# Row-maximum pass of the global attention spread over all 25 key chunks, running up to two query blocks ahead

A Trainium2 kernel in raw Bass, reviewed for correctness before it was run.

## The reference

~~~python
import numpy as np
import jax
import jax.numpy as jnp
def _softmax(x, axis=-1):
    return jax.nn.softmax(x, axis=axis)
def _gelu(x):
    return jax.nn.gelu(x, approximate=True)
def _silu(x):
    return jax.nn.silu(x)
def _sigmoid(x):
    return jax.nn.sigmoid(x)
def _layernorm(x, axis=-1, eps=1e-05):
    m = jnp.mean(x, axis=axis, keepdims=True)
    v = jnp.var(x, axis=axis, keepdims=True)
    return (x - m) / jnp.sqrt(v + eps)
def _scatter_add(tgt, idx, src, axis=0):
    return tgt.at[idx].add(src)
def _segment_sum(src, seg, n):
    return jax.ops.segment_sum(src, seg, n)
kernel_name = 'mk_conv_attn_hybrid_d2_conv_nchw512_r4_bd6749'
def setup_inputs(seed: int=0):
    np.random.seed(seed)
    _w = jnp.asarray
    def _rec_inputs():
        import jax
        import jax.numpy as jnp
        _gk = jax.random.key(seed)
        x = -0.0003957 + 1 * jax.random.normal(jax.random.fold_in(_gk, 1), (8, 128, 56, 56), jnp.float32)
        return x
    x = _rec_inputs()
    def _L0_conv_setup():
        import jax, jax.numpy as jnp
        import numpy as np
        KSZ = 7
        HEADS = 16
        DIM = 128
        key = jax.random.key(seed)
        k0, k1, k2, k3 = jax.random.split(key, 4)
        B, C, H, W = (8, DIM, 56, 56)
        x = jax.random.normal(k0, (B, C, H, W), jnp.float32)
        qkv_w = jax.random.normal(k1, (3 * C, C), jnp.float32) * 0.02
        rpb = jax.random.normal(k2, (HEADS, 2 * KSZ - 1, 2 * KSZ - 1), jnp.float32) * 0.02
        proj_w = jax.random.normal(k3, (C, C), jnp.float32) * 0.02
        proj_b = jnp.zeros((C,), jnp.float32)
        return {'x': x, 'qkv_w': qkv_w, 'rpb': rpb, 'proj_w': proj_w, 'proj_b': proj_b}
    _L0_conv_all = _L0_conv_setup()
    _L0_conv_in = {k: v for k, v in _L0_conv_all.items() if k in ('qkv_w', 'rpb', 'proj_w', 'proj_b')}
    del _L0_conv_all
    def _L1_attn_setup():
        import jax, jax.numpy as jnp
        import numpy as np
        EMBED_DIM = 128
        NUM_HEADS = 8
        HEAD_DIM = EMBED_DIM // NUM_HEADS
        def _split_heads(x, B, S):
            return x.reshape(B, S, NUM_HEADS, HEAD_DIM).transpose(0, 2, 1, 3)
        key = jax.random.key(seed)
        ks = jax.random.split(key, 6)
        B, S, D = (2, 1024, EMBED_DIM)
        scale = 1.0 / np.sqrt(D)
        inputs = jax.random.normal(ks[0], (B, S, D), dtype=jnp.float32)
        Wq = jax.random.normal(ks[1], (D, D), dtype=jnp.float32) * scale
        Wk = jax.random.normal(ks[2], (D, D), dtype=jnp.float32) * scale
        Wv = jax.random.normal(ks[3], (D, D), dtype=jnp.float32) * scale
        Wo = jax.random.normal(ks[4], (D, D), dtype=jnp.float32) * scale
        zeros = jnp.zeros((D,), dtype=jnp.float32)
        return {'inputs': inputs, 'Wq': Wq, 'bq': zeros, 'Wk': Wk, 'bk': zeros, 'Wv': Wv, 'bv': zeros, 'Wo': Wo, 'bo': zeros}
    _L1_attn_all = _L1_attn_setup()
    _L1_attn_in = {k: v for k, v in _L1_attn_all.items() if k in ('Wq', 'bq', 'Wk', 'bk', 'Wv', 'bv', 'Wo', 'bo')}
    del _L1_attn_all
    def _L1_ffn_setup():
        import jax, jax.numpy as jnp
        import numpy as np
        BLOCK = 16
        NF4_TABLE = jnp.array([-1.0, -0.6961928009986877, -0.5250730514526367, -0.39491748809814453, -0.28444138169288635, -0.18477343022823334, -0.09105003625154495, 0.0, 0.07958029955625534, 0.16093020141124725, 0.24611230194568634, 0.33791524171829224, 0.44070982933044434, 0.5626170039176941, 0.7229568362236023, 1.0], dtype=jnp.float32)
        def _dequant_nf4(qidx, scales):
            w = NF4_TABLE[qidx].reshape(-1, BLOCK) * scales[:, None]
            return w.reshape(qidx.shape)
        key = jax.random.key(seed)
        k1, k2, k3, k4 = jax.random.split(key, 4)
        x = jax.random.normal(k1, (4, 2048, 128), dtype=jnp.float32)
        qidx = jax.random.randint(k2, (128, 128), 0, 16, dtype=jnp.int32)
        scales = jax.random.uniform(k3, (1024,), dtype=jnp.float32)
        W = jax.random.normal(k4, (128, 128), dtype=jnp.float32) * (1.0 / np.sqrt(512.0))
        return {'x': x, 'qidx': qidx, 'scales': scales, 'W': W}
    _L1_ffn_all = _L1_ffn_setup()
    _L1_ffn_in = {k: v for k, v in _L1_ffn_all.items() if k in ('qidx', 'scales', 'W')}
    del _L1_ffn_all
    return {'x': x, 'L0_conv_qkv_w': _L0_conv_in['qkv_w'], 'L0_conv_rpb': _L0_conv_in['rpb'], 'L0_conv_proj_w': _L0_conv_in['proj_w'], 'L0_conv_proj_b': _L0_conv_in['proj_b'], 'L1_attn_Wq': _L1_attn_in['Wq'], 'L1_attn_bq': _L1_attn_in['bq'], 'L1_attn_Wk': _L1_attn_in['Wk'], 'L1_attn_bk': _L1_attn_in['bk'], 'L1_attn_Wv': _L1_attn_in['Wv'], 'L1_attn_bv': _L1_attn_in['bv'], 'L1_attn_Wo': _L1_attn_in['Wo'], 'L1_attn_bo': _L1_attn_in['bo'], 'L1_ffn_qidx': _L1_ffn_in['qidx'], 'L1_ffn_scales': _L1_ffn_in['scales'], 'L1_ffn_W': _L1_ffn_in['W']}
def reference(x, L0_conv_qkv_w, L0_conv_rpb, L0_conv_proj_w, L0_conv_proj_b, L1_attn_Wq, L1_attn_bq, L1_attn_Wk, L1_attn_bk, L1_attn_Wv, L1_attn_bv, L1_attn_Wo, L1_attn_bo, L1_ffn_qidx, L1_ffn_scales, L1_ffn_W):
    import jax
    import jax.numpy as jnp
    def _L0_conv_ref(x, qkv_w, rpb, proj_w, proj_b):
        import jax, jax.numpy as jnp
        import numpy as np
        KSZ = 7
        HEADS = 16
        DIM = 128
        B, C, H, W = x.shape
        h, d = (HEADS, C // HEADS)
        scale = d ** (-0.5)
        r = KSZ // 2
        xf = x.transpose(0, 2, 3, 1)
        qkv = (xf @ qkv_w.T).reshape(B, H, W, 3, h, d).transpose(3, 0, 4, 1, 2, 5)
        q, k, v = (qkv[0] * scale, qkv[1], qkv[2])
        si = jnp.clip(jnp.arange(H) - r, 0, H - KSZ)
        sj = jnp.clip(jnp.arange(W) - r, 0, W - KSZ)
        ii = jnp.arange(H)
        jj = jnp.arange(W)
        logits = []
        for a in range(KSZ):
            ka = jnp.take(k, si + a, axis=2)
            bias_i = rpb[:, si + a - ii + (KSZ - 1)]
            for c in range(KSZ):
                kac = jnp.take(ka, sj + c, axis=3)
                bj = sj + c - jj + (KSZ - 1)
                l = jnp.einsum('bhijd,bhijd->bhij', q, kac) + bias_i[:, :, bj][None]
                logits.append(l)
        logits = jnp.stack(logits, axis=-1)
        attn = jax.nn.softmax(logits, axis=-1)
        out = jnp.zeros_like(q)
        t = 0
        for a in range(KSZ):
            va = jnp.take(v, si + a, axis=2)
            for c in range(KSZ):
                vac = jnp.take(va, sj + c, axis=3)
                out = out + attn[..., t, None] * vac
                t += 1
        out = out.transpose(0, 2, 3, 1, 4).reshape(B, H, W, C)
        y = out @ proj_w.T + proj_b
        return y.transpose(0, 3, 1, 2)
    def _L1_attn_ref(inputs, Wq, bq, Wk, bk, Wv, bv, Wo, bo):
        import jax, jax.numpy as jnp
        import numpy as np
        EMBED_DIM = 128
        NUM_HEADS = 8
        HEAD_DIM = EMBED_DIM // NUM_HEADS
        def _split_heads(x, B, S):
            return x.reshape(B, S, NUM_HEADS, HEAD_DIM).transpose(0, 2, 1, 3)
        B, S, D = inputs.shape
        q = _split_heads(inputs @ Wq + bq, B, S)
        k = _split_heads(inputs @ Wk + bk, B, S)
        v = _split_heads(inputs @ Wv + bv, B, S)
        scale = 1.0 / jnp.sqrt(jnp.asarray(HEAD_DIM, dtype=inputs.dtype))
        scores = jnp.einsum('bhqd,bhkd->bhqk', q, k) * scale
        weights = jax.nn.softmax(scores, axis=-1)
        attn = jnp.einsum('bhqk,bhkd->bhqd', weights, v)
        attn = attn.transpose(0, 2, 1, 3).reshape(B, S, D)
        return attn @ Wo + bo
    def _L1_ffn_ref(x, qidx, scales, W):
        import jax, jax.numpy as jnp
        import numpy as np
        BLOCK = 16
        NF4_TABLE = jnp.array([-1.0, -0.6961928009986877, -0.5250730514526367, -0.39491748809814453, -0.28444138169288635, -0.18477343022823334, -0.09105003625154495, 0.0, 0.07958029955625534, 0.16093020141124725, 0.24611230194568634, 0.33791524171829224, 0.44070982933044434, 0.5626170039176941, 0.7229568362236023, 1.0], dtype=jnp.float32)
        def _dequant_nf4(qidx, scales):
            w = NF4_TABLE[qidx].reshape(-1, BLOCK) * scales[:, None]
            return w.reshape(qidx.shape)
        w_lora = _dequant_nf4(qidx, scales)
        y = jnp.einsum('bsd,od->bso', x, w_lora)
        out = jnp.einsum('bsd,od->bso', y, W)
        return out
    def _gn(v, G=32, eps=1e-05):
        B_, C_, H_, W_ = v.shape
        g = v.reshape(B_, G, C_ // G, H_, W_)
        m = jnp.mean(g, axis=(2, 3, 4), keepdims=True)
        s = jnp.var(g, axis=(2, 3, 4), keepdims=True)
        return ((g - m) / jnp.sqrt(s + eps)).reshape(v.shape)
    def _ln_c(v, eps=1e-06):
        m = jnp.mean(v, axis=1, keepdims=True)
        s = jnp.var(v, axis=1, keepdims=True)
        return (v - m) / jnp.sqrt(s + eps)
    def _ln_t(v, eps=1e-05):
        m = jnp.mean(v, axis=-1, keepdims=True)
        s = jnp.var(v, axis=-1, keepdims=True)
        return (v - m) / jnp.sqrt(s + eps)
    def _to_tokens(v):
        B_, C_, H_, W_ = v.shape
        return v.reshape(B_, C_, H_ * W_).transpose(0, 2, 1)
    def _from_tokens(t, like):
        B_, C_, H_, W_ = like.shape
        return t.transpose(0, 2, 1).reshape(B_, C_, H_, W_)
    x = x + _L0_conv_ref(_gn(x), L0_conv_qkv_w, L0_conv_rpb, L0_conv_proj_w, L0_conv_proj_b)
    t = _to_tokens(x)
    t = t + _L1_attn_ref(_ln_t(t), L1_attn_Wq, L1_attn_bq, L1_attn_Wk, L1_attn_bk, L1_attn_Wv, L1_attn_bv, L1_attn_Wo, L1_attn_bo)
    t = t + _L1_ffn_ref(_ln_t(t), L1_ffn_qidx, L1_ffn_scales, L1_ffn_W)
    x = _from_tokens(t, x)
    return x
_drawn_inputs = setup_inputs
def setup_inputs(seed=0):
    import zlib
    import numpy as np
    out = dict(_drawn_inputs(seed))
    spreads = {'L0_conv_proj_b': (0.0, 0.1),
     'L1_attn_bq': (0.0, 0.671),
     'L1_attn_bk': (0.0, 0.8),
     'L1_attn_bv': (0.0, 0.1),
     'L1_attn_bo': (0.0, 0.1)}
    factors = {'L0_conv_qkv_w': 7.764, 'L0_conv_rpb': 8.0, 'L0_conv_proj_w': 7.777}
    for name, (base, spread) in spreads.items():
        noise = np.random.default_rng([zlib.crc32(name.encode()), seed]).standard_normal(out[name].shape)
        drawn = base * np.exp(spread * noise) if base else spread * noise
        out[name] = jnp.asarray(drawn.astype(out[name].dtype))
    for name, factor in factors.items():
        out[name] = (out[name] * factor).astype(out[name].dtype)
    return out
~~~

## The kernel before

This version passed the check below.

Parts that the change does not touch are left out, as marked.

~~~python
from contextlib import ExitStack
import numpy as np
import concourse.bass as bass
from concourse import mybir
F32 = mybir.dt.float32
BF16 = mybir.dt.bfloat16
I32 = mybir.dt.int32
ALU = mybir.AluOpType
ACT = mybir.ActivationFunctionType
AX = mybir.AxisListType
P = 128
SIDE = 56
TOK = SIDE * SIDE
BLK = 448
NBLK = TOK // BLK
KSZ = 7
NHEADS = 16
NDIM = P // NHEADS
QI, QJ = 2, 4
WI, WJ = QI + KSZ - 1, QJ + KSZ - 1
KEYS = WI * WJ
UNITS = SIDE // QJ
STRIPS = SIDE // QI
PADJ = KSZ // 2
WIDE = SIDE + 2 * PADJ
VROW = SIDE * 2
MASKED = -1.0e30
ROW_TYPES = [0, 1, 2, STRIPS - 2, STRIPS - 1]
S_BANK = [5, 5, 4]
KPAD = 96
PRIMED = 8
TURN_BANKS = [3, 4, 5, 7]
AHEADS = 8
ADIM = P // AHEADS
GH = 4
GROUPS = AHEADS // GH
CHUNKS = -(-TOK // P)
LAST = TOK - (CHUNKS - 1) * P
Q_PARTS = [0, 1, 2, 0, 1, 0]
K_PARTS = [0, 0, 0, 1, 1, 2]
ROWS = len(Q_PARTS) * ADIM
ROWSM = ROWS + 3
AUNITS = GROUPS * NBLK
QCH = 4
QN = BLK // QCH
MAXES = QCH * GH * NBLK
SPREAD_AT, INVERT_AT, PROJECT_AT, UPDATE_AT, TAIL_DONE = 0, 1, 3, 4, 5
MAX_CHUNKS = 23
def max_steps(c):
    return range(-(-MAXES * min(c, MAX_CHUNKS) // MAX_CHUNKS), -(-MAXES * min(c + 1, MAX_CHUNKS) // MAX_CHUNKS))
def max_banks(beside):
    last, steps = {}, []
    for m in range(MAXES):
        if not beside:
            bank = [0, 1, 2, 3, 4][m % 5]
        elif m in range(max_steps(TAIL_DONE).start):
            bank = [4, 5][m % 2]
        else:
            bank = [7, 4, 5][(m - max_steps(TAIL_DONE).start) % 3]
        steps.append((bank, last.get(bank)))
        last[bank] = m
    return steps
def max_step(m):
    return m // (GH * NBLK), m // NBLK % GH, m % NBLK
OWN = 7
NF4 = [-1.0, -0.6961928009986877, -0.5250730514526367, -0.39491748809814453, -0.28444138169288635,
       -0.18477343022823334, -0.09105003625154495, 0.0, 0.07958029955625534, 0.16093020141124725,
       0.24611230194568634, 0.33791524171829224, 0.44070982933044434, 0.5626170039176941,
       0.7229568362236023, 1.0]
NF4_BLOCK = 16
def shape_constants():
    c = np.zeros((P, 4 * P + GH + 3), np.float32)
    p = np.arange(P)
    c[:, 0:P] = np.eye(P)
    c[:, P:2 * P] = 1.0 / P
    c[:, 2 * P:3 * P] = (p[:, None] // 4 == p[None, :] // 4) / 4.0
    c[:, 3 * P:4 * P] = p[:, None] == 32 * (p[None, :] // 32) + ADIM
    c[:, 4 * P:4 * P + GH] = (p[:, None] % 32) // NDIM == np.arange(GH)[None, :]
    c[:, 4 * P + GH] = 1e-5
    c[:, 4 * P + GH + 1] = 1.0
    return c
def window_row(strip):
    return min(max(QI * strip - KSZ // 2, 0), SIDE - WI)
def first_key(i):
    return min(max(i - KSZ // 2, 0), SIDE - KSZ)
def hybrid_block(nc, images, x, consts, qkv_wT, rpb, proj_wT, proj_b, Wq, bq, Wk, bk, Wv, bv, Wo, bo,
                 qidx, scales, WT, out):
    vT_dram = nc.dram_tensor("vT_padded", (SIDE * WIDE, P), F32, kind="Internal").ap()
    with ExitStack() as ctx:
        def sb(name, shape, dt=F32):
            return ctx.enter_context(nc.sbuf_tensor(name, shape, dt))
        def sem(name):
            return ctx.enter_context(nc.semaphore(name))
        X = sb("X", [P, TOK])
        C = sb("C", [P, consts.shape[1]])
# ... lines 96 to 101 left out
        W_q, W_k, W_v = sb("W_q", [P, P]), sb("W_k", [P, P]), sb("W_v", [P, P])
        W_o = sb("W_o", [P, GROUPS, P])
        W_ffn = sb("W_ffn", [P, P])
        bias_cols = sb("bias_cols", [P, 4])
        bv_rows = sb("bv_rows", [P, P])
        nat_bias = sb("nat_bias", [P, len(ROW_TYPES), 3, KEYS])
        KP = sb("KP", [P, GROUPS, GH, TOK], BF16)
        stats = sb("stats", [P, NBLK, 6])
# ... lines 110 to 117 left out
        arena = sb("arena", [P, 32192])
        def part(at, n, dt=F32):
            v = arena[:, at:at + n]
            return v if dt == F32 else v.bitcast(dt)
        QP = part(0, GROUPS * GH * TOK // 2, BF16).rearrange("p (g t) -> p g t", g=GROUPS)
        q_parts = part(12800, 4704, BF16).rearrange("p (n t) -> p n t", n=3)
        k_parts = part(17504, 4704, BF16).rearrange("p (n t) -> p n t", n=3)
        VA = part(22208, 6400).rearrange("p (c h e) -> p c h e", c=CHUNKS, h=AHEADS)
        PB = part(28608, 3584).rearrange("p (s h t) -> p s h t", s=2, h=GH)
        XN = part(28608, TOK)
        SD, SQ = part(0, TOK), part(12800, TOK)
# ... lines 129 to 133 left out
        QB = part(10192, 2 * UNITS * 32).rearrange("p (s u e) -> p s u e", s=2, u=UNITS)
        KS = part(11088, 2 * WI * WIDE).rearrange("p (s n) -> p s n", s=2)
        SC = part(12080, 2 * UNITS * KEYS).rearrange("p (s u k) -> p s u k", s=2, u=UNITS)
        PT = part(14320, 2 * UNITS * P).rearrange("p (s u e) -> p s u e", s=2, u=UNITS)
        VP = part(17904, 2 * UNITS * P).rearrange("p (s u e) -> p s u e", s=2, u=UNITS)
        SUMS = part(21488, 64).rearrange("p (a s n) -> p a s n", a=2, s=2)
        PVM = part(23280, BLK)
        NM = part(23728, 32).rearrange("p (s n) -> p s n", s=2)
        On = part(23760, TOK)
        W_up, codes = part(1000, P), part(1200, P, I32)
        PS = ctx.enter_context(nc.psum_tensor("PS", [P, 8, 512], F32))
# ... lines 145 to 167 left out
        v_ones = sem("v_ones")
        parts_in = [sem("parts_in0"), sem("parts_in1")]
        max_scores, max_read = sem("max_scores"), sem("max_read")
        max_turned, shift_split, shift_in = sem("max_turned"), sem("shift_split"), sem("shift_in")
        sums_log, sums_inverse = sem("sums_log"), sem("sums_inverse")
# ... lines 173 to 179 left out
        reader = {GN: "dve", NQ: "act", NK: "dve", NV: "act", PROJ: "dve", M2: "dve", V2: "act", AQ: "act",
                  AK: "act", AV: "dve", M3: "dve", V3: "act", FFN: "dve"}
        count = {s: 2 if s == GN else NBLK for s in reader}
        ready_base = {s: sum(count[t] for t in range(s)) for s in reader}
        READY = sum(count.values())
        count[GN] = 1
        freed_base = {s: sum(count[t] for t in range(s) if reader[t] == reader[s]) for s in reader}
        FREED = {e: sum(count[t] for t in reader if reader[t] == e) for e in ("dve", "act")}
        freed = {"dve": freed_dve, "act": freed_act}
        def wait_block(eng, b, stage, j):
            eng.wait_ge(block_ready, b * READY + (ready_base[stage] + j + 1))
        def wait_freed(eng, b, stage, j):
            eng.wait_ge(freed[reader[stage]], b * FREED[reader[stage]] + (freed_base[stage] + j + 1))
        def apart(eng):
            eng.sem_inc(paced, 1)
        def blk(t, j):
            return t[:, j * BLK:(j + 1) * BLK]
        def unit_index(b, unit):
            g, i, d = unit
            return b * AUNITS + (i + (g * NBLK + d))
        def columns(unit):
            g, i, d = unit
            start = i * BLK + d * BLK
            return slice(start, start + BLK) if isinstance(i, int) else bass.ds(start, BLK)
        def unit_queries(unit, h, at=0, n=BLK):
            g, i, d = unit
            start = i * (GH * BLK) + ((d * GH + h) * BLK + at)
            return slice(start, start + n) if isinstance(i, int) else bass.ds(start, n)
        def attention_units(eng, body):
            for g in range(GROUPS):
                body((g, 0, 0), (g, 0, 1), (g - 1, NBLK - 1, 0) if g else None)
                with eng.Fori(1, NBLK - 1) as i:
                    body((g, i, 0), (g, i, 1), (g, i, -1))
                body((g, NBLK - 1, 0), (g + 1, 0, 0) if g + 1 < GROUPS else None, (g, NBLK - 1, -1))
        LAST_UNIT = (GROUPS - 1, NBLK - 1, 0)
        block = ctx.enter_context(nc.Block())
        @block.sync
        def _(sp):
            for s in (biased, turned_read, out_strip, pv_in, exp_done, attn_read, x_updated, pv_done):
                sp.sem_inc(s, PRIMED)
            sp.sem_inc(shift_in, 16 * PRIMED)
            def load(dst, src):
                sp.dma_start(dst, src).then_inc(weights_in, 16)
            load(C[:, :], consts)
            load(W_qkv[:, :], qkv_wT)
            load(W_proj[:, :], proj_wT)
# ... lines 226 to 234 left out
            sp.wait_ge(setup_dve, 1)
            for g in range(GROUPS):
                for j in range(GH):
                    h = g * GH + j
# ... lines 239 to 241 left out
            for t, j0 in enumerate((0, QJ, SIDE - QJ)):
                for qi in range(QI):
                    for qj in range(QJ):
                        j = j0 + qj
                        at = first_key(j) - (j0 - PADJ)
                        rx = first_key(j) - j + KSZ - 1
                        q = qi * QJ + qj
                        sp.dma_start(stage1[q:P:QI * QJ, t, :, at:at + KSZ],
                                     rpb[:, :, rx:rx + KSZ]).then_inc(table_cols_in, 16)
            sp.wait_ge(table_cols_in, 16 * 3 * QI * QJ)
            for r, s in enumerate(ROW_TYPES):
                for q in range(QI * QJ):
                    i = QI * s + q // QJ
                    at = first_key(i) - window_row(s)
                    ry = first_key(i) - i + KSZ - 1
                    sp.dma_start(nat_bias[q:P:QI * QJ, r, :, at * WJ:(at + KSZ) * WJ],
                                 stage1[q:P:QI * QJ, :, ry:ry + KSZ, :].rearrange("p t r k -> p t (r k)")
                                 ).then_inc(table_rows_in, 16)
# ... lines 260 to 263 left out
            sp.wait_ge(vpad_out, 32)
            sp.wait_ge(table_rows_in, 16 * len(ROW_TYPES) * QI * QJ)
            xv = x.rearrange("b c y x -> b c (y x)")
            yv = out.rearrange("b c y x -> b c (y x)")
# ... lines 268 to 272 left out
            with sp.Fori(0, images) as b:
# ... lines 274 to 295 left out
                for g in range(GROUPS):
                    for h in range(GH):
                        c0 = (g * GH + h) * ADIM
                        for n in range(len(Q_PARTS)):
                            sp.dma_start(QP[n * ADIM:(n + 1) * ADIM, g, :].rearrange(
                                             "p (i h t) -> p i h t", h=GH, t=BLK)[:, :, h, :],
                                         q_parts[c0:c0 + ADIM, Q_PARTS[n], :]).then_inc(parts_in[g], 16)
                            sp.dma_start(KP[n * ADIM:(n + 1) * ADIM, g, h, :],
                                         k_parts[c0:c0 + ADIM, K_PARTS[n], :]).then_inc(parts_in[g], 16)
                def send_shift(g, i):
                    unit = (g, i, 0)
                    for n in range(3):
                        sp.wait_ge(shift_split, unit_index(b, unit) * 3 + (n + 1))
                        sp.dma_start(QP[ROWS + n:ROWS + n + 1, g, unit_queries(unit, 0, n=GH * BLK)]
                                     .rearrange("p (o t) -> p o t", t=QN), shift_parts[:, n, :]
# ... lines 311 to 321 left out
        def _(pool):
# ... lines 323 to 325 left out
            with pool.Fori(0, images) as b:
# ... lines 327 to 357 left out
                queries(1, 1)
                with pool.Fori(0, STRIPS // 2 - 1) as t:
                    for k in range(2):
                        subtract_max(base + (t * 2 + k), k)
# ... lines 362 to 377 left out
                nc.gpsimd.tensor_tensor(k_parts[:, 2, :], k_rest, k_parts[:, 1, :],
                                        ALU.subtract).then_inc(k_split, 1)
                nc.gpsimd.memset(VA[:, 0:CHUNKS - 1, :, ADIM:32], 1.0).then_inc(v_ones, 1)
                nc.gpsimd.memset(VA[0:LAST, CHUNKS - 1, :, ADIM:32], 1.0).then_inc(v_ones, 1)
                pool.wait_ge(v_ones, b * 3 + 2)
                apart(pool)
                nc.gpsimd.memset(VA[LAST:P, CHUNKS - 1, :, :], 0.0).then_inc(v_ones, 1)
                pool.wait_ge(v_ones, b * 3 + 3)
                apart(pool)
                def split_shift(unit):
                    u = unit_index(b, unit)
                    pool.wait_ge(shift_negated, u + 1)
                    apart(pool)
                    nc.gpsimd.tensor_copy(shift_parts[:, 0, :], shift[:, 0, :]).then_inc(shift_split, 1)
                    pool.wait_ge(shift_split, u * 3 + 1)
                    nc.gpsimd.tensor_tensor(shift[:, 1, :], shift[:, 0, :], shift_parts[:, 0, :],
                                            ALU.subtract).then_inc(shift_chain, 1)
                    pool.wait_ge(shift_chain, u + 1)
                    apart(pool)
                    nc.gpsimd.tensor_copy(shift_parts[:, 1, :], shift[:, 1, :]).then_inc(shift_split, 1)
                    pool.wait_ge(shift_split, u * 3 + 2)
                    nc.gpsimd.tensor_tensor(shift_parts[:, 2, :], shift[:, 1, :], shift_parts[:, 1, :],
                                            ALU.subtract).then_inc(shift_split, 1)
                def normalise_unit(unit):
                    pool.wait_ge(sums_inverse, unit_index(b, unit) + 1)
                    nc.gpsimd.tensor_tensor(normed[:, :], tail[:, 0, :], tail[:, 1, :], ALU.mult).then_inc(attn_normed, 1)
                def attention_unit(unit, after, before):
                    if before is not None:
                        normalise_unit(before)
                    if after is not None:
                        split_shift(after)
                split_shift((0, 0, 0))
                attention_units(pool, attention_unit)
                normalise_unit(LAST_UNIT)
                wait_freed(pool, b, FFN, NBLK - 1)
        @block.tensor
        def _(pe):
            mm = nc.tensor.matmul
            pe.wait_ge(setup_dve, len(NF4) + 2)
            pe.wait_ge(weights_in, 16 * 22)
            pe.wait_ge(setup_pool, 1)
            mm(PS[:, 0, 0:P], normed[:, 0:P], W_up, start=True, stop=True).then_inc(setup_pe, 1)
            pe.wait_ge(setup_dve, len(NF4) + 3)
            with pe.Fori(0, images) as b:
                for n in range(2):
                    pe.wait_ge(gn_cols, b * 3 + (n + 1))
                    mm(PS[:, 7, n:n + 1], group_w, gn[:, 3 * n:3 * n + 1], start=True,
                       stop=True).then_inc(block_ready, 1)
                pe.wait_ge(gn_cols, b * 3 + 3)
                for j in range(NBLK):
                    mm(PS[:, j, 0:BLK], W_qkv[:, 0:P], blk(XN, j), start=True, stop=True).then_inc(block_ready, 1)
                for j in range(NBLK):
                    wait_freed(pe, b, NQ, j)
                    mm(PS[:, j, 0:BLK], W_qkv[:, P:2 * P], blk(XN, j), start=True, stop=True).then_inc(block_ready, 1)
                for j in range(NBLK):
                    wait_freed(pe, b, NK, j)
                    for c in range(4):
                        t0 = (4 * j + c) * VROW
                        m = mm(PS[0:VROW, j, c * P:(c + 1) * P], XN[:, t0:t0 + VROW], W_qkv[:, 2 * P:3 * P],
                               start=True, stop=True)
                    m.then_inc(block_ready, 1)
                wait_freed(pe, b, NV, NBLK - 1)
                pe.wait_ge(pads_zero, b * 3 + 3)
                base = b * STRIPS
                s_at = [(0, u) if u < 5 else (1, u - 5) if u < 10 else (2, u - 10) for u in range(UNITS)]
                def scores(n, k):
                    pe.wait_ge(keys_strip, n + 1)
# ... lines 445 to 448 left out
                    for u in range(UNITS):
                        bk_, at = s_at[u]
                        for g in range(4):
                            r = slice(32 * g, 32 * g + 32)
# ... lines 453 to 464 left out
                def values(n, k, visit):
# ... lines 466 to 468 left out
                    for u in range(UNITS):
                        for g in range(4):
                            m = mm(PS[32 * g:32 * g + 32, 6, 32 * u:32 * u + 32],
                                   VP[0:KPAD, k, u, 32 * g:32 * g + 32], PT[0:KPAD, k, u, 32 * g:32 * g + 32],
                                   start=True, stop=True, tile_position=(0, 32 * g))
                    m.then_inc(pv_in, 1)
                VIS = 16 * WI
# ... lines 476 to 478 left out
                turn(base, 0)
                with pe.Fori(1, STRIPS // 2) as t:
                    scores(base + t * 2, 0)
                    values(base + (t * 2 - 2), 0, b * per + t * VIS)
# ... lines 483 to 490 left out
                for j in range(NBLK):
                    mm(PS[:, j, 0:BLK], W_proj[:, :], blk(On, j), start=True, stop=True).then_inc(block_ready, 1)
                def layer_norm(mean_stage, var_stage, before, visit):
                    for j in range(NBLK):
                        wait_freed(pe, b, before, j) if before is not None else None
                        mm(PS[:, j, 0:BLK], mean_w, blk(X, j), start=True, stop=True).then_inc(block_ready, 1)
                    for j in range(NBLK):
                        wait_freed(pe, b, mean_stage, j)
                        pe.wait_ge(squared, b * (2 * NBLK) + (visit * NBLK + j + 1))
                        mm(PS[:, j, 0:BLK], mean_w, blk(SQ, j), start=True, stop=True).then_inc(block_ready, 1)
                layer_norm(M2, V2, PROJ, 0)
                for j in range(NBLK):
                    wait_freed(pe, b, V2, j)
                    pe.wait_ge(normed_in, b * (2 * NBLK) + (j + 1))
                    mm(PS[:, j, 0:BLK], W_q[:, :], blk(XN, j), start=True, stop=True).then_inc(block_ready, 1)
                for j in range(NBLK):
                    wait_freed(pe, b, AQ, j)
                    mm(PS[:, j, 0:BLK], W_k[:, :], blk(XN, j), start=True, stop=True).then_inc(block_ready, 1)
                for j in range(NBLK):
                    wait_freed(pe, b, AK, j)
                    for c in range(4 * j, min(4 * j + 4, CHUNKS)):
                        n = LAST if c == CHUNKS - 1 else P
                        m = mm(PS[0:n, j, (c % 4) * P:(c % 4 + 1) * P], XN[:, c * P:c * P + n], W_v[:, :],
                               start=True, stop=True)
                    m.then_inc(block_ready, 1)
                wait_freed(pe, b, AV, NBLK - 1)
                def score_for_max(unit, m, beside):
                    q, h, j = max_step(m)
                    bank, read = max_banks(beside)[m]
                    if read is not None:
                        pe.wait_ge(max_read, unit_index(b, unit) * MAXES + (read + 1))
                    mm(PS[0:QN, bank, 0:BLK], QP[0:ROWS, unit[0], unit_queries(unit, h, q * QN, QN)],
                       KP[0:ROWS, unit[0], h, j * BLK:(j + 1) * BLK], start=True, stop=True).then_inc(max_scores, 1)
                def turn_maxima(unit):
                    pe.wait_ge(row_max_in, unit_index(b, unit) + 1)
                    apart(pe)
                    nc.tensor.transpose(PS[0:GH * QCH, 7, 0:QN], row_max[0:QN, :],
                                        ident[0:QN, 0:QN]).then_inc(max_turned, 1)
                def spread(unit):
                    pe.wait_ge(attn_read, unit_index(b, unit) + (1 + PRIMED))
                    pe.wait_ge(x_updated, unit_index(b, unit) + PRIMED)
                    mm(PS[:, 7, 0:BLK], pick_sum, tail[:, 0, :], start=True, stop=True).then_inc(sums_spread, 1)
                def project(unit):
                    pe.wait_ge(attn_normed, unit_index(b, unit) + 1)
                    mm(PS[:, 7, 0:BLK], W_o[:, unit[0], :], normed[:, :], start=True,
                       stop=True).then_inc(attn_proj, 1)
                def attention_unit(unit, after, before):
                    e = unit_index(b, unit)
                    g = unit[0]
                    def weigh(c):
                        pe.wait_ge(exp_done, e * (2 * CHUNKS) + (2 * c + 2 + PRIMED))
                        if c == 0:
                            pe.wait_ge(attn_read, e + PRIMED)
                        for h in range(GH):
                            m = mm(PS[32 * h:32 * h + 32, 6, 0:BLK], VA[:, c, g * GH + h, :],
                                   PB[:, c % 2, h, :], start=(c == 0), stop=(c == CHUNKS - 1),
                                   tile_position=(0, 32 * h))
                        m.then_inc(pv_done, 1)
                    def scores_turned(c, p):
                        n = LAST if c == CHUNKS - 1 else P
                        pe.wait_ge(exp_done, e * (2 * CHUNKS) + (2 * c + p - 1 + PRIMED))
                        if n < P:
                            apart(pe)
                        for h in (2 * p, 2 * p + 1):
                            m = mm(PS[0:n, h, 0:BLK], KP[0:ROWSM, g, h, c * P:c * P + n],
                                   QP[0:ROWSM, g, unit_queries(unit, h)], start=True, stop=True)
                        m.then_inc(st_ready, 1)
                    if after is not None and after[0] != g:
                        pe.wait_ge(parts_in[after[0]], (b + 1) * (16 * 2 * GH * len(Q_PARTS)))
                    for c in range(CHUNKS):
                        steps = list(max_steps(c)) if after is not None else []
                        if c == TAIL_DONE and before is not None and after is not None:
                            pe.wait_ge(x_updated, e + PRIMED)
                            apart(pe)
                        def maxima(n):
                            for m in steps[:n]:
                                score_for_max(after, m, True)
                            del steps[:n]
                        maxima(1 if c else len(steps))
                        if c == 0:
                            pe.wait_ge(shift_in, (e + 1) * (16 * 3) + 16 * PRIMED)
                        scores_turned(c, 0)
                        maxima(1)
                        scores_turned(c, 1)
                        maxima(1)
                        if c > 0:
                            weigh(c - 1)
                        maxima(len(steps))
                        if c == SPREAD_AT and before is not None:
                            spread(before)
                        if c == PROJECT_AT and before is not None:
                            project(before)
                        if c == MAX_CHUNKS and after is not None:
                            turn_maxima(after)
                    weigh(CHUNKS - 1)
                pe.wait_ge(parts_in[0], (b + 1) * (16 * 2 * GH * len(Q_PARTS)))
                for m in range(MAXES):
                    score_for_max((0, 0, 0), m, False)
                turn_maxima((0, 0, 0))
                pe.wait_ge(v_ones, b * 3 + 3)
                attention_units(pe, attention_unit)
                spread(LAST_UNIT)
                project(LAST_UNIT)
                pe.wait_ge(x_updated, b * AUNITS + (AUNITS + PRIMED))
                layer_norm(M3, V3, None, 1)
                for j in range(NBLK):
                    wait_freed(pe, b, V3, j)
                    pe.wait_ge(normed_in, b * (2 * NBLK) + (NBLK + j + 1))
                    mm(PS[:, j, 0:BLK], W_ffn[:, :], blk(XN, j), start=True, stop=True).then_inc(block_ready, 1)
                wait_freed(pe, b, FFN, NBLK - 1)
        @block.scalar
        def _(act):
            act.wait_ge(weights_in, 16 * 22)
            with act.Fori(0, images) as b:
# ... lines 605 to 617 left out
                def keys(n, row, k, first):
                    if not first:
                        act.wait_ge(scores_in, n - 1)
                    src = Kn[:, bass.ds(row * WIDE, WI * WIDE)] if not isinstance(row, int) else \
                        Kn[:, row * WIDE:(row + WI) * WIDE]
                    nc.scalar.activation(KS[:, k, :], src, ACT.Copy).then_inc(keys_strip, 1)
# ... lines 624 to 627 left out
                def read_turned(n, k):
                    for c in range(4):
                        act.wait_ge(turned, n * 4 + (c + 1))
                        if c == 0:
                            act.wait_ge(pv_in, n + (PRIMED - 1))
                        u0, u1 = 4 * c, min(4 * c + 4, UNITS)
                        nc.scalar.activation(PT[0:KEYS, k, u0:u1, :].rearrange("p u e -> p (u e)"),
                                             PS[0:KEYS, TURN_BANKS[c], 0:(u1 - u0) * P], ACT.Copy).then_inc(turned_read, 1)
# ... lines 636 to 670 left out
                def negate_maxima(unit):
                    u = unit_index(b, unit)
                    act.wait_ge(max_turned, u + 1)
                    act.wait_ge(shift_in, u * (16 * 3) + 16 * PRIMED)
                    nc.scalar.activation(shift[:, 0, :], PS[0:GH * QCH, 7, 0:QN], ACT.Copy,
                                         scale=-1.0).then_inc(shift_negated, 1)
                def read_sums(unit):
                    u = unit_index(b, unit)
                    act.wait_ge(pv_done, u * CHUNKS + (CHUNKS + PRIMED))
                    act.wait_ge(x_updated, u + PRIMED)
                    nc.scalar.activation(tail[:, 0, :], PS[:, 6, 0:BLK], ACT.Copy).then_inc(attn_read, 1)
                def invert_sums(unit):
                    u = unit_index(b, unit)
                    act.wait_ge(sums_spread, u + 1)
                    nc.scalar.activation(tail[:, 1, :], PS[:, 7, 0:BLK], ACT.Ln).then_inc(sums_log, 1)
                    act.wait_ge(sums_log, u + 1)
                    nc.scalar.activation(tail[:, 1, :], tail[:, 1, :], ACT.Exp, scale=-1.0).then_inc(sums_inverse, 1)
                def attention_unit(unit, after, before):
                    e = unit_index(b, unit)
                    for c in range(CHUNKS):
                        n = LAST if c == CHUNKS - 1 else P
                        if c == INVERT_AT and before is not None:
                            invert_sums(before)
                        if c == MAX_CHUNKS + 1 and after is not None:
                            negate_maxima(after)
                        for p in range(2):
                            act.wait_ge(st_ready, e * (2 * CHUNKS) + (2 * c + p + 1))
                            if p == 0:
                                act.wait_ge(pv_done, e * CHUNKS + (c - 1 + PRIMED if c else PRIMED))
                            nc.scalar.activation(PB[0:n, c % 2, 2 * p:2 * p + 2, :], PS[0:n, 2 * p:2 * p + 2, 0:BLK],
                                                 ACT.Exp, scale=float(ADIM) ** -0.5).then_inc(exp_done, 1)
                    read_sums(unit)
                negate_maxima((0, 0, 0))
                attention_units(act, attention_unit)
                invert_sums(LAST_UNIT)
                layer_norm(M3, V3)
        @block.vector
        def _(dve):
            V = nc.vector
# ... lines 710 to 715 left out
            for k, value in enumerate(NF4):
                V.tensor_scalar(term, codes, float(k), value, ALU.is_equal, ALU.mult).then_inc(dve_chain, 1)
                dve.wait_ge(dve_chain, k + 1)
                if k == 0:
                    V.tensor_copy(w, term).then_inc(setup_dve, 1)
                else:
                    V.tensor_tensor(w, w, term, ALU.add).then_inc(setup_dve, 1)
                dve.wait_ge(setup_dve, k + 2)
# ... lines 724 to 727 left out
            V.tensor_copy(W_ffn[:, :], PS[:, 0, 0:P]).then_inc(setup_dve, 1)
            dve.wait_ge(table_rows_in, 16 * len(ROW_TYPES) * QI * QJ)
            dve.wait_ge(vpad_out, 32)
            with dve.Fori(0, images) as b:
                chain = [0]
                def own(ins, alone=False):
                    ins.then_inc(dve_chain, 1)
                    chain[0] += 1
                    dve.wait_ge(dve_chain, b * OWN + (len(NF4) + chain[0]))
                    if alone:
                        apart(dve)
# ... lines 739 to 760 left out
                def add_bias(n, k, row_type, first):
# ... lines 762 to 771 left out
                    dve.wait_ge(biased, n * 6 + 5 + PRIMED)
                    V.tensor_reduce(NM[:, k, 0:UNITS], SC[:, k, :, :], AX.X, ALU.max, negate=True).then_inc(biased, 1)
                def sum_up(n, k):
                    dve.wait_ge(exps, n + 1)
# ... lines 776 to 791 left out
                ROW = QI * SIDE
                add_bias(base, 0, 0, True)
                sum_up(base, 0)
                add_bias(base + 1, 1, 1, True)
                sum_up(base + 1, 1)
                with dve.Fori(1, STRIPS // 2 - 1) as t:
                    for k in range(2):
                        add_bias(base + (t * 2 + k), k, 2, False)
# ... lines 800 to 823 left out
                V.tensor_tensor(q_parts[:, 2, :], q_rest, q_parts[:, 1, :], ALU.subtract).then_inc(q_split, 1)
                for j in range(NBLK):
                    wait_block(dve, b, AV, j)
                    m = min(4, CHUNKS - 4 * j)
                    n = LAST if m == 1 else P
                    V.tensor_tensor(VA[0:n, 4 * j:4 * j + m, :, 0:ADIM],
                                    PS[0:n, j, 0:m * P].rearrange("p (c h e) -> p c h e", c=m, h=AHEADS),
                                    bv_rows[0:n, :].rearrange("p (o h e) -> p o h e", o=1, h=AHEADS)
                                    .to_broadcast([n, m, AHEADS, ADIM]), ALU.add).then_inc(freed_dve, 1)
                def take_max(unit, m, beside):
                    q, h, j = max_step(m)
                    dve.wait_ge(max_scores, unit_index(b, unit) * MAXES + (m + 1))
                    V.tensor_reduce(block_max[0:QN, h * QCH + q, j:j + 1], PS[0:QN, max_banks(beside)[m][0], 0:BLK],
                                    AX.X, ALU.max).then_inc(max_read, 1)
                def row_maxima(unit):
                    dve.wait_ge(max_read, (unit_index(b, unit) + 1) * MAXES)
                    V.tensor_reduce(row_max[0:QN, :], block_max[0:QN, :, :], AX.X, ALU.max).then_inc(row_max_in, 1)
                def update_x(unit):
                    dve.wait_ge(attn_proj, unit_index(b, unit) + 1)
                    xb = X[:, columns(unit)]
                    if unit[0] == 0:
                        ins = V.scalar_tensor_tensor(out=xb, in0=PS[:, 7, 0:BLK], scalar=bias_cols[:, 3:4],
                                                     in1=xb, op0=ALU.add, op1=ALU.add)
                    else:
                        ins = V.tensor_tensor(xb, xb, PS[:, 7, 0:BLK], ALU.add)
                    ins.then_inc(x_updated, 1)
                def attention_unit(unit, after, before):
                    for c in range(CHUNKS):
                        if before is not None and c == UPDATE_AT:
                            update_x(before)
                        for m in max_steps(c) if after is not None else ():
                            take_max(after, m, True)
                        if c == MAX_CHUNKS and after is not None:
                            row_maxima(after)
                for m in range(MAXES):
                    take_max((0, 0, 0), m, False)
                row_maxima((0, 0, 0))
                attention_units(dve, attention_unit)
                update_x(LAST_UNIT)
                dve.wait_ge(x_updated, b * AUNITS + (AUNITS + PRIMED))
                layer_norm(M3, V3, 1)
                for j in range(NBLK):
                    wait_block(dve, b, FFN, j)
                    V.tensor_tensor(blk(X, j), blk(X, j), PS[:, j, 0:BLK], ALU.add).then_inc(freed_dve, 1)
                assert chain[0] == OWN, chain
def kernel(x, L0_conv_qkv_w, L0_conv_rpb, L0_conv_proj_w, L0_conv_proj_b, L1_attn_Wq, L1_attn_bq, L1_attn_Wk,
           L1_attn_bk, L1_attn_Wv, L1_attn_bv, L1_attn_Wo, L1_attn_bo, L1_ffn_qidx, L1_ffn_scales, L1_ffn_W):
    import concourse.bacc as bacc
    from concourse.bass_utils import run_bass_kernel_spmd
    args = {
# ... lines 874 to 880 left out
    for name, a in args.items():
        a = np.ascontiguousarray(a)
        arrays[f"in_{name}"] = a
        aps[name] = nc.dram_tensor(f"in_{name}", a.shape, mybir.dt.from_np(a.dtype), kind="ExternalInput").ap()
    aps["out"] = nc.dram_tensor("out_y", arrays["in_x"].shape, F32, kind="ExternalOutput").ap()
    hybrid_block(nc, arrays["in_x"].shape[0], **aps)
    r = run_bass_kernel_spmd(nc, [arrays], core_ids=[0])
    return r.results[0]["out_y"]
~~~

## The change

The maxima for the next query block used to be packed into the first 23 key chunks of the current block. They are now spread evenly over all 25 chunks: chunks 23 and 24 already score the first steps of the block after next, and the following body finishes the rest. This keeps TensorE and VectorE evenly loaded near the end of each block and at its start. The opening pass for the first block also uses a sixth PSUM bank, and the unit loop now hands each engine its neighbours at distances -1, 0, 1 and 2.

~~~diff
--- before.py
+++ after.py
@@ -46,21 +46,23 @@
 MAXES = QCH * GH * NBLK
 SPREAD_AT, INVERT_AT, PROJECT_AT, UPDATE_AT, TAIL_DONE = 0, 1, 3, 4, 5
 MAX_CHUNKS = 23
 def max_steps(c):
-    return range(-(-MAXES * min(c, MAX_CHUNKS) // MAX_CHUNKS), -(-MAXES * min(c + 1, MAX_CHUNKS) // MAX_CHUNKS))
+    at = (c - MAX_CHUNKS) % CHUNKS
+    return range(-(-MAXES * at // CHUNKS), -(-MAXES * (at + 1) // CHUNKS))
+FIRST_STEPS = max_steps(0).start
 def max_banks(beside):
     last, steps = {}, []
     for m in range(MAXES):
         if not beside:
-            bank = [0, 1, 2, 3, 4][m % 5]
-        elif m in range(max_steps(TAIL_DONE).start):
+            bank = m % 6
+        elif m < max_steps(TAIL_DONE).start:
             bank = [4, 5][m % 2]
         else:
             bank = [7, 4, 5][(m - max_steps(TAIL_DONE).start) % 3]
         steps.append((bank, last.get(bank)))
         last[bank] = m
-    return steps
+    return steps, last
 def max_step(m):
     return m // (GH * NBLK), m // NBLK % GH, m % NBLK
 OWN = 7
 NF4 = [-1.0, -0.6961928009986877, -0.5250730514526367, -0.39491748809814453, -0.28444138169288635,
@@ -206,12 +208,16 @@
             start = i * (GH * BLK) + ((d * GH + h) * BLK + at)
             return slice(start, start + n) if isinstance(i, int) else bass.ds(start, n)
         def attention_units(eng, body):
             for g in range(GROUPS):
-                body((g, 0, 0), (g, 0, 1), (g - 1, NBLK - 1, 0) if g else None)
-                with eng.Fori(1, NBLK - 1) as i:
-                    body((g, i, 0), (g, i, 1), (g, i, -1))
-                body((g, NBLK - 1, 0), (g + 1, 0, 0) if g + 1 < GROUPS else None, (g, NBLK - 1, -1))
+                def near(i, d):
+                    k = g * NBLK + i + d
+                    return (k // NBLK, k % NBLK, 0) if 0 <= k < AUNITS else None
+                body({d: near(0, d) for d in (-1, 0, 1, 2)})
+                with eng.Fori(1, NBLK - 2) as i:
+                    body({d: (g, i, d) for d in (-1, 0, 1, 2)})
+                for i in (NBLK - 2, NBLK - 1):
+                    body({d: near(i, d) for d in (-1, 0, 1, 2)})
         LAST_UNIT = (GROUPS - 1, NBLK - 1, 0)
         block = ctx.enter_context(nc.Block())
         @block.sync
         def _(sp):
@@ -400,9 +406,10 @@
                                             ALU.subtract).then_inc(shift_split, 1)
                 def normalise_unit(unit):
                     pool.wait_ge(sums_inverse, unit_index(b, unit) + 1)
                     nc.gpsimd.tensor_tensor(normed[:, :], tail[:, 0, :], tail[:, 1, :], ALU.mult).then_inc(attn_normed, 1)
-                def attention_unit(unit, after, before):
+                def attention_unit(units):
+                    unit, after, before = units[0], units[1], units[-1]
                     if before is not None:
                         normalise_unit(before)
                     if after is not None:
                         split_shift(after)
@@ -515,11 +522,16 @@
                     m.then_inc(block_ready, 1)
                 wait_freed(pe, b, AV, NBLK - 1)
                 def score_for_max(unit, m, beside):
                     q, h, j = max_step(m)
-                    bank, read = max_banks(beside)[m]
+                    u = unit_index(b, unit)
+                    bank, read = max_banks(beside)[0][m]
                     if read is not None:
-                        pe.wait_ge(max_read, unit_index(b, unit) * MAXES + (read + 1))
+                        pe.wait_ge(max_read, u * MAXES + (read + 1))
+                    elif beside and bank != 7:
+                        second = isinstance(unit[1], int) and unit == (0, 1, 0)
+                        last = max_banks(not second)[1][bank]
+                        pe.wait_ge(max_read, u * MAXES + (last + 1 - MAXES))
                     mm(PS[0:QN, bank, 0:BLK], QP[0:ROWS, unit[0], unit_queries(unit, h, q * QN, QN)],
                        KP[0:ROWS, unit[0], h, j * BLK:(j + 1) * BLK], start=True, stop=True).then_inc(max_scores, 1)
                 def turn_maxima(unit):
                     pe.wait_ge(row_max_in, unit_index(b, unit) + 1)
@@ -533,9 +545,10 @@
                 def project(unit):
                     pe.wait_ge(attn_normed, unit_index(b, unit) + 1)
                     mm(PS[:, 7, 0:BLK], W_o[:, unit[0], :], normed[:, :], start=True,
                        stop=True).then_inc(attn_proj, 1)
-                def attention_unit(unit, after, before):
+                def attention_unit(units):
+                    unit, after, before = units[0], units[1], units[-1]
                     e = unit_index(b, unit)
                     g = unit[0]
                     def weigh(c):
                         pe.wait_ge(exp_done, e * (2 * CHUNKS) + (2 * c + 2 + PRIMED))
@@ -554,20 +567,21 @@
                         for h in (2 * p, 2 * p + 1):
                             m = mm(PS[0:n, h, 0:BLK], KP[0:ROWSM, g, h, c * P:c * P + n],
                                    QP[0:ROWSM, g, unit_queries(unit, h)], start=True, stop=True)
                         m.then_inc(st_ready, 1)
-                    if after is not None and after[0] != g:
-                        pe.wait_ge(parts_in[after[0]], (b + 1) * (16 * 2 * GH * len(Q_PARTS)))
                     for c in range(CHUNKS):
-                        steps = list(max_steps(c)) if after is not None else []
+                        later = units[1 if c < MAX_CHUNKS else 2]
+                        steps = list(max_steps(c)) if later is not None else []
+                        if c == MAX_CHUNKS and later is not None and later[0] != g:
+                            pe.wait_ge(parts_in[later[0]], (b + 1) * (16 * 2 * GH * len(Q_PARTS)))
                         if c == TAIL_DONE and before is not None and after is not None:
                             pe.wait_ge(x_updated, e + PRIMED)
                             apart(pe)
                         def maxima(n):
                             for m in steps[:n]:
-                                score_for_max(after, m, True)
+                                score_for_max(later, m, True)
                             del steps[:n]
-                        maxima(1 if c else len(steps))
+                        maxima(1)
                         if c == 0:
                             pe.wait_ge(shift_in, (e + 1) * (16 * 3) + 16 * PRIMED)
                         scores_turned(c, 0)
                         maxima(1)
@@ -585,8 +599,10 @@
                     weigh(CHUNKS - 1)
                 pe.wait_ge(parts_in[0], (b + 1) * (16 * 2 * GH * len(Q_PARTS)))
                 for m in range(MAXES):
                     score_for_max((0, 0, 0), m, False)
+                for m in range(FIRST_STEPS):
+                    score_for_max((0, 1, 0), m, True)
                 turn_maxima((0, 0, 0))
                 pe.wait_ge(v_ones, b * 3 + 3)
                 attention_units(pe, attention_unit)
                 spread(LAST_UNIT)
@@ -684,9 +700,10 @@
                     act.wait_ge(sums_spread, u + 1)
                     nc.scalar.activation(tail[:, 1, :], PS[:, 7, 0:BLK], ACT.Ln).then_inc(sums_log, 1)
                     act.wait_ge(sums_log, u + 1)
                     nc.scalar.activation(tail[:, 1, :], tail[:, 1, :], ACT.Exp, scale=-1.0).then_inc(sums_inverse, 1)
-                def attention_unit(unit, after, before):
+                def attention_unit(units):
+                    unit, after, before = units[0], units[1], units[-1]
                     e = unit_index(b, unit)
                     for c in range(CHUNKS):
                         n = LAST if c == CHUNKS - 1 else P
                         if c == INVERT_AT and before is not None:
@@ -832,9 +849,9 @@
                                     .to_broadcast([n, m, AHEADS, ADIM]), ALU.add).then_inc(freed_dve, 1)
                 def take_max(unit, m, beside):
                     q, h, j = max_step(m)
                     dve.wait_ge(max_scores, unit_index(b, unit) * MAXES + (m + 1))
-                    V.tensor_reduce(block_max[0:QN, h * QCH + q, j:j + 1], PS[0:QN, max_banks(beside)[m][0], 0:BLK],
+                    V.tensor_reduce(block_max[0:QN, h * QCH + q, j:j + 1], PS[0:QN, max_banks(beside)[0][m][0], 0:BLK],
                                     AX.X, ALU.max).then_inc(max_read, 1)
                 def row_maxima(unit):
                     dve.wait_ge(max_read, (unit_index(b, unit) + 1) * MAXES)
                     V.tensor_reduce(row_max[0:QN, :], block_max[0:QN, :, :], AX.X, ALU.max).then_inc(row_max_in, 1)
@@ -846,19 +863,23 @@
                                                      in1=xb, op0=ALU.add, op1=ALU.add)
                     else:
                         ins = V.tensor_tensor(xb, xb, PS[:, 7, 0:BLK], ALU.add)
                     ins.then_inc(x_updated, 1)
-                def attention_unit(unit, after, before):
+                def attention_unit(units):
+                    unit, after, before = units[0], units[1], units[-1]
                     for c in range(CHUNKS):
                         if before is not None and c == UPDATE_AT:
                             update_x(before)
-                        for m in max_steps(c) if after is not None else ():
-                            take_max(after, m, True)
                         if c == MAX_CHUNKS and after is not None:
                             row_maxima(after)
+                        later = units[1 if c < MAX_CHUNKS else 2]
+                        for m in max_steps(c) if later is not None else ():
+                            take_max(later, m, True)
                 for m in range(MAXES):
                     take_max((0, 0, 0), m, False)
                 row_maxima((0, 0, 0))
+                for m in range(FIRST_STEPS):
+                    take_max((0, 1, 0), m, True)
                 attention_units(dve, attention_unit)
                 update_x(LAST_UNIT)
                 dve.wait_ge(x_updated, b * AUNITS + (AUNITS + PRIMED))
                 layer_norm(M3, V3, 1)
~~~

## The check

The check is the build for the chip, then a run in the instruction-level simulator with its race detector on. The run must end, and the outputs must be finite and agree with the reference within bounds. The ways it can end:

A. it passes
B. a data race: two accesses to the same memory (SBUF, PSUM or DRAM) that nothing orders, a PSUM bank conflict among them
C. a semaphore race: a wait that different increments can meet, or an increment or clear that is not ordered with a wait and can change what the wait sees
D. deadlock or hang: instructions wait on each other for ever, whether the build finds the cycle, the simulator stops, or the run times out
E. NaN or inf turns up in an output or on the way
F. wrong values: finite, but they differ from the reference by more than the check allows
G. a read of memory that was never written or still holds another tile's data, or an access out of bounds
H. the build refuses the kernel: no space, an operand or instruction that the hardware rules do not allow, or a check of the builder such as low-precision accumulation
I. the chip stops the program with an error

## The review, before the run

**Step partition.** `CHUNKS`=25 and `MAXES`=112.
- With `at = (c - MAX_CHUNKS) % CHUNKS`, chunk 23 takes steps 0–4 and chunk 24 takes 5–8.
- Chunk 0 takes 9–13, chunk 5 starts at 32, and chunk 22 ends at 111.
- The ranges tile 0..111 once, and `FIRST_STEPS`=9.

**Unit sequence.** Static body 0, `Fori(1, NBLK - 2)` for 1–4, then static 5 and 6.
- Unit 1 gets steps 0–8 in the prologue and 9–111 in body 0.
- Every later unit gets 0–8 from `units[2]` and 9–111 from `units[1]` one body later.
- Bodies 12 and 13 have no `units[2]`, and unit 13 is finished in body 12.
- PE and DVE use the same `later` expression, so `max_scores` and `max_read` each advance 14·112 per image in matching order.
- The largest dynamic query slice (i=4, d=2) ends at 12544 = `GH*TOK`, in bounds.

**Banks 4 and 5 across units.** Within a unit, the `read` wait orders reuse. Steps 0 and 1 have `read` None and now wait on the previous unit.
- Beside schedule: last[4]=111 and last[5]=109, so the targets are (u-1)·112+112 and (u-1)·112+110.
- Unit (0,1,0) follows the `m % 6` schedule: last[4]=106 and last[5]=107, which the `second` test selects.
- The `isinstance` guard keeps loop expressions out of the tuple comparison. Wait values stay positive because u≥1.

**Bank 7.** Steps 0–31 use only 4 and 5, so chunks 23, 24 and 0–4 leave bank 7 to the transpose, spread, logarithm, projection and X update.
- Step 32 runs in chunk 5, after `pe.wait_ge(x_updated, e + PRIMED)`.
- In body 0, `shift_in` covers ACT's read of the transposed maxima.
- `turn_maxima` waits for `row_max_in`, which follows all 112 reads, including step 110 in bank 7.

**Banks 0–5 in the prologue.** Bank 5 is newly used there. `wait_freed(pe, b, AV, NBLK - 1)` has released it. `scores_turned` reuses banks 0–3 only after `turn_maxima((0, 0, 0))`.

**Deadlock.**
- In chunk 23 the first `later` scores need only maxima that DVE took by chunk 22. DVE runs `row_maxima(after)` before `take_max(later, …)`, so PE reaches the transpose.
- In chunk 4, DVE's `update_x` waits for the projection PE issued at the end of chunk 3. Steps 27 and 28 need only reads 25 and 26.
- Chunk 0 now waits for `shift_in` after one score. That chain needs ACT's chunk 24, Pool and the DMAs, none of which depends on PE's chunk 0.

**Group change.** `parts_in[later[0]]` is waited on before the first group 1 score, in chunk 23 of body 5. Score matmuls read `QP[0:ROWS]`, while shift DMAs write rows 96–98.

**row_max.** Steps 9 onward of the next unit are issued after the transpose on PE. DVE's wait on their `max_scores` therefore orders its next write of `row_max` after that read.

**Least trusted place: `block_max`.** `row_maxima(after)` reads all of it. The next DVE instruction may be `take_max(later, 0)`, which overwrites column 0. Formerly the first score of a unit followed `turn_maxima`, so `row_max_in` ordered the pair. Now those scores precede the transpose, and only DVE program order separates read from write. This is write-after-read on one in-order engine. The later instruction first streams 448 PSUM elements before writing one. The Trainium skill's VectorE page measures stale data for same-engine read-after-write, and that direction is still guarded by `max_read >= (u+1)*MAXES`. Values are right in order. The remaining risk is a detector that also demands a semaphore for this direction.

**Numerics, dtypes and uninitialised reads.** Operands and arithmetic are unchanged, and each `block_max` column is rewritten before its next reduction.

Chances: A 0.74, B 0.14, C 0.02, D 0.04, E 0.01, F 0.02, G 0.01, H 0.02, I 0.00.

Forecast: A.

## The result

The version failed with a data race.

~~~text
RaceCondition: Single-core race (core 0)
WRITE(block_max) without proper synchronization with prior op READ(block_max) which is DVE instruction #512, but this WRITE is only synchronized with DVE instructions through #511.
Prior Instruction I-13125 : DVE TensorReduce wait:S[max_read]>=R[DVE_tmp_13122] out=[dt.float32@row_max_set:[[16, 112], [1, 16]]] in=[dt.float32@block_max_set:[[112, 112], [7, 16], [1, 7]]] op=AluOpType.max axis=AxisListType.X  update:S[row_max_in]++1
Current Instruction I-13129 : DVE TensorReduce wait:S[max_scores]>=R[DVE_tmp_13126] out=[dt.float32@block_max_set:[[112, 112], [1, 1]]] in=[dt.float32@PS_set+2048:[[4096, 112], [1, 448]]] op=AluOpType.max axis=AxisListType.X  update:S[max_read]++1
~~~

## The repair

A later version passed the same check. Against the failing version:

~~~diff
--- before.py
+++ after.py
@@ -849,18 +849,19 @@
                                     .to_broadcast([n, m, AHEADS, ADIM]), ALU.add).then_inc(freed_dve, 1)
                 def take_max(unit, m, beside):
                     q, h, j = max_step(m)
                     dve.wait_ge(max_scores, unit_index(b, unit) * MAXES + (m + 1))
                     V.tensor_reduce(block_max[0:QN, h * QCH + q, j:j + 1], PS[0:QN, max_banks(beside)[0][m][0], 0:BLK],
                                     AX.X, ALU.max).then_inc(max_read, 1)
                 def row_maxima(unit):
                     dve.wait_ge(max_read, (unit_index(b, unit) + 1) * MAXES)
                     V.tensor_reduce(row_max[0:QN, :], block_max[0:QN, :, :], AX.X, ALU.max).then_inc(row_max_in, 1)
+                    dve.wait_ge(row_max_in, unit_index(b, unit) + 1)
                 def update_x(unit):
                     dve.wait_ge(attn_proj, unit_index(b, unit) + 1)
                     xb = X[:, columns(unit)]
                     if unit[0] == 0:
                         ins = V.scalar_tensor_tensor(out=xb, in0=PS[:, 7, 0:BLK], scalar=bias_cols[:, 3:4],
                                                      in1=xb, op0=ALU.add, op1=ALU.add)
                     else:
                         ins = V.tensor_tensor(xb, xb, PS[:, 7, 0:BLK], ALU.add)
                     ins.then_inc(x_updated, 1)
~~~

## Why

The reported fault is an unordered write-after-read on `block_max`, between two consecutive VectorE instructions.

The reader is `row_maxima`: `V.tensor_reduce(row_max[0:QN, :], block_max[0:QN, :, :], AX.X, ALU.max).then_inc(row_max_in, 1)`. It reads all 16 × 7 columns, which is the message's input `[[112, 112], [7, 16], [1, 7]]`.

The writer can be identified from its operands. Its output starts at the first element of `block_max`, so `h * QCH + q` = 0 and `j` = 0, and by `max_step` that is step m = 0. Its input `PS_set+2048` is bank 4, since each bank holds 512 elements. Bank 4 at step 0 belongs to the `beside` schedule, `[4, 5][m % 2]`; the opening schedule would give bank 0. So the writer is `take_max(..., 0, True)` for the unit that is scored ahead.

Two places put this pair side by side. One is the opening, where `row_maxima((0, 0, 0))` is followed by `take_max((0, 1, 0), m, True)`. The other is chunk 23, where `row_maxima(after)` is followed by `take_max(later, m, True)`. The opening runs first. The message's operands fit both, but counting VectorE's instructions from the start makes #512 the opening's `row_maxima`, so the message names the opening.

What VectorE has waited for explains "only synchronized with DVE instructions through #511". `row_maxima` waits on `max_read` for all 112 steps of its unit, so every earlier `take_max` is known to be finished. `row_maxima` itself, #512, signals only `row_max_in`, and VectorE waits on that nowhere in the code shown. The writer waits on `max_scores`, so the remaining question is what TensorE knew when it issued that score.
- In the failing version the score waits only on `max_read`. For unit (0,1,0), step 0, in the first image, the target is 112 + 106 + 1 − 112 = 107. For the later units of that image it is u·112. Neither value says that the reduction into `row_max` has finished.
- The only TensorE wait on `row_max_in` in the code shown is in `turn_maxima`. It now comes after the score of step 0: after the `FIRST_STEPS` loop in the opening, and at the end of chunk 23 in the bodies.

Before the change, step 0 of every unit after an image's first was scored in chunk 0 of a body, after `turn_maxima` of the previous unit. The path from `row_max_in` through `turn_maxima` and the score to `max_scores` therefore ordered the pair. Scoring ahead of the transpose removed that path.

The repair is one line in `row_maxima`: `dve.wait_ge(row_max_in, unit_index(b, unit) + 1)`. There is one increment per unit, so the count matches. VectorE cannot issue the next `take_max` until the reduction has completed. Because the line sits inside the helper, it covers both places. It is a real ordering edge, not a way around the checker.

The new step partition, the sixth opening bank, the `elif beside and bank != 7` waits, the moved `parts_in` wait and the neighbour dictionary stand unchanged in the version that passed, so none of them had to be undone. Moving only the opening's `turn_maxima` above its `FIRST_STEPS` loop would leave the chunk 23 pair open (not run).

## On a chip

Harm on a chip is not shown and looks unlikely: the writer must stream 448 PSUM elements before it produces its single result, while the earlier reduction has only 112 elements per partition to read. The Trainium skill's VectorE page measures stale data for a same-engine read-after-write without a semaphore and reports nothing for write-after-read between two instructions, so this rests on the code's operand sizes and not on a measurement.

## The review in hindsight

The review named the cause but chose another letter. Under "Least trusted place" it picked `block_max`, the two instructions, and the lost path: "Now those scores precede the transpose, and only DVE program order separates read from write." All of that matches the tool's message.

The step that went wrong came next: "This is write-after-read on one in-order engine. The later instruction first streams 448 PSUM elements before writing one." Those are arguments about the likely result on hardware. The check asks whether anything orders the two accesses, and the review bet, without settling it, that the race detector takes issue order as ordering. It named the doubt but gave B as a whole only 0.14.

The code offered a hint, though not proof. VectorE's own finished work is made known through semaphores: `own` waits on `dve_chain`, and `row_maxima` waits on `max_read`, which VectorE itself increments. Listing every semaphore VectorE had waited on before step 0 would have shown `max_read` and `max_scores` among others, but not `row_max_in`. The previous version, which passed, had that ordering through `turn_maxima`, so the change took away the only edge.

Nothing in the rest of the review is contradicted: the partition, banks, counts and deadlock analysis all stand in the version that passed.

## What to carry to other kernels

When work is moved ahead of an instruction that waits, list every ordering that wait supplied to other buffers, including pairs that lie wholly on another engine. For each scratch buffer that is read and then rewritten by one engine, find a semaphore path from the reader's completion to the writer, or an explicit drain between the two; here the check did not accept VectorE's issue order alone, even for write-after-read. If the path ran through another engine and is gone, let the engine wait on the reader's own increment.
